# A change to a kernel

A Trainium2 kernel in raw Bass. Each change is traced through the code before it is run; then its result is given, and at the end why.

## The inputs

From the reference program:

~~~python
kernel_name = 'mk_rec_standalone_d1_rec_r8_42b6b2'
_drawn_inputs = setup_inputs
def setup_inputs(seed: int=0):
    np.random.seed(seed)
    _w = jnp.asarray
    def _rec_inputs():
        import jax
        import jax.numpy as jnp
        _rk = jax.random.key(seed)
        r_x = -0.000520686 + 1.00062 * jax.random.normal(jax.random.fold_in(_rk, 1), (2048, 32, 32), jnp.float32)
        return r_x
    r_x = _rec_inputs()
    def _L0_rec_setup():
        import jax, jax.numpy as jnp
        import numpy as np
        def _cin(x, Ws, bs):
            B, F, D = x.shape
            h = x
            directs = []
            n_layers = len(Ws)
            for i, (W, b) in enumerate(zip(Ws, bs)):
                O = W.shape[0]
                H = h.shape[1]
                z = jnp.einsum('bhd,bmd,ohm->bod', h, x, W.reshape(O, H, F))
                z = jax.nn.relu(z + b[None, :, None])
                if i < n_layers - 1:
                    half = O // 2
                    h, direct = (z[:, :half, :], z[:, half:, :])
                else:
                    direct = z
                directs.append(direct)
            out = jnp.concatenate(directs, axis=1)
            return jnp.sum(out, axis=-1)
        key = jax.random.key(seed)
        ks = jax.random.split(key, 4)
        B, F, D = (256, 32, 32)
        x = jax.random.normal(ks[0], (B, F, D), dtype=jnp.float32)
        W0 = jax.random.normal(ks[1], (128, 32 * F), dtype=jnp.float32) * 0.05
        W1 = jax.random.normal(ks[2], (128, 64 * F), dtype=jnp.float32) * 0.05
        W2 = jax.random.normal(ks[3], (1, 64 * F), dtype=jnp.float32) * 0.05
        return {'x': x, 'W0': W0, 'b0': jnp.zeros((128,), jnp.float32), 'W1': W1, 'b1': jnp.zeros((128,), jnp.float32), 'W2': W2, 'b2': jnp.zeros((1,), jnp.float32)}
    _L0_rec_all = _L0_rec_setup()
    _L0_rec_in = {k: v for k, v in _L0_rec_all.items() if k in ('W0', 'b0', 'W1', 'b1', 'W2', 'b2')}
    del _L0_rec_all
    return {'r_x': r_x, 'L0_rec_W0': _L0_rec_in['W0'], 'L0_rec_b0': _L0_rec_in['b0'], 'L0_rec_W1': _L0_rec_in['W1'], 'L0_rec_b1': _L0_rec_in['b1'], 'L0_rec_W2': _L0_rec_in['W2'], 'L0_rec_b2': _L0_rec_in['b2']}
def setup_inputs(seed=0):
    import zlib
    import numpy as np
    out = dict(_drawn_inputs(seed))
    spreads = {'L0_rec_b0': (0.0, 0.1), 'L0_rec_b1': (0.0, 0.1)}
    factors = {}
    for name, (base, spread) in spreads.items():
        noise = np.random.default_rng([zlib.crc32(name.encode()), seed]).standard_normal(out[name].shape)
        drawn = base * np.exp(spread * noise) if base else spread * noise
        out[name] = jnp.asarray(drawn.astype(out[name].dtype))
    for name, factor in factors.items():
        out[name] = (out[name] * factor).astype(out[name].dtype)
    return out
~~~

## The kernel

This version passes the check below.

~~~python
from contextlib import ExitStack
import concourse.bass as bass
from concourse import mybir
F32 = mybir.dt.float32
F32R = mybir.dt.float32r
ALU = mybir.AluOpType
RELU = mybir.ActivationFunctionType.Relu
COPY = mybir.ActivationFunctionType.Copy
AX_X = mybir.AxisListType.X
P = 128
Q = 32
BUFS = 4
def cin_kernel(nc, r_x, W0, b0, W1, b1, W2, b2, out):
    B, F, D = r_x.shape
    O = W0.shape[0]
    H = O // 2
    C = 512
    CB = C // D
    NC = B // CB
    NT = F // 4
    HI_LAG = 2
    XQ_LAG = 4
    G = 16
    T0 = 4
    CQ = C // 4
    UNITS = [(0, 0, 4, "pool"), (1, 0, 4, "pool"), (0, 4, 4, "dve"), (1, 4, 2, "pool"), (1, 6, 2, "pool")]
    NU = len(UNITS)
    NS = sum(how is not None for *_, how in UNITS)
    FIRST = [sum(u[2] for u in UNITS[:n]) for n in range(NU + 1)]
    NTS = FIRST[NS]
    MADE = [0, 2, 1, 3, 4]
    ORDER_ACT = ["layer 2", 0, 2, 1, "x", "16", "layer 1", 3, 4, "h"]
    ZPOS = 1
    VPOS = None
    UPOS = 0
    TAKEN = [0, 4, 2, 1, 3]
    def tiles(n):
        return slice(FIRST[n], FIRST[n + 1])
    def parts(n):
        return [slice(t, t + 2) for t in range(FIRST[n], FIRST[n + 1], 2)]
    assert F == Q and D == Q and O == P and NC % BUFS == 0 and NC > 2 * BUFS
    with ExitStack() as ctx:
        def sb(name, shape, dtype=F32):
            return ctx.enter_context(nc.sbuf_tensor(name, shape, dtype))
        def ps(name, shape):
            return ctx.enter_context(nc.psum_tensor(name, shape, F32))
        def sem(name):
            return ctx.enter_context(nc.semaphore(name))
        x4 = sb("x4", [P, C])
        xlo = sb("xlo", [P, BUFS, T0, C])
        xhi = sb("xhi", [P, 2, NT - T0, C])
        xq = sb("xq", [P, 2, CQ])
        prod0 = sb("prod0", [P, T0, C])
        xa = sb("xa", [P, C])
        xb = sb("xb", [P, C])
        prod16 = sb("prod16", [P, C])
        prod16r = sb("prod16r", [P, C], F32R)
        prod1 = sb("prod1", [P, 2 * NT, C])
        prodh = sb("prodh", [P, NTS, C], F32R)
        prodl = sb("prodl", [P, NTS, C], F32R)
        h2 = sb("h2", [P, C // 2])
        direct = sb("direct", [P, BUFS, C])
        v = sb("v", [P, CQ])
        zlast = sb("zlast", [P, B // 4])
        sums = sb("sums", [P, B])
        prod1flat = prod1[:, :, :].rearrange("p t n -> p (t n)")
        w0raw = prod1flat[:, 0:F * F]
        w1raw = prod0[:, :, :].rearrange("p t n -> p (t n)")
        wdbl = prod1flat[:, F * F:F * F + 3 * F * (2 * F + 1)].rearrange("p (n k) -> p n k", n=3)
        w16flat = prod1flat[:, 0:BUFS * (P + G)]
        w16 = w16flat.rearrange("p (k s) -> p k s", s=P + G)
        outT = prod1flat[:, 0:B // P * (O + 1)].rearrange("p (g k o) -> p g k o", k=4, o=O + 1)
        W = F * F + 3 * F * (2 * F + 1)
        w1rot = sums[:, 0:2 * F * F].rearrange("p (a r i) -> p a r i", a=2, i=F)
        w0rot = prod1flat[:, W:W + (F // 2 + 1) * F].rearrange("p (r i) -> p r i", i=F)
        w0T = sb("w0T", [P, T0, O])
        w16h = sb("w16h", [P, BUFS, O], F32R)
        w16l = sb("w16l", [P, BUFS, O], F32R)
        w1Th = sb("w1Th", [P, NTS, O], F32R)
        w1Tl = sb("w1Tl", [P, NTS, O], F32R)
        w2s = sb("w2s", [P, 2 * F])
        small = sb("biases_and_qsel", [P, 7])
        b0s, b1s, b2s = (small[:, n:n + 1] for n in range(3))
        ident = sb("ident", [P, P])
        qsel = small[:, 3:7]
        z0 = ps("z0", [P, C])
        z1 = [ps(f"z1_{i}", [P, C]) for i in range(2)]
        h1 = [[ps("ha_0", [P, C]), ps("ha_1", [P, C])], [ps("hb", [P, C])] * 2]
        xps = ps("xps", [P, C])
        uz = ps("uz", [P, C])
        u = uz[:, 0:CQ]
        zT = uz[:, CQ:CQ + 4]
        s_w0 = sem("w0_in")
        s_w1 = sem("w1_in")
        s_w = sem("small_weights_in")
        s_w1d = sem("w1_doubled")
        s_first = sem("chunk0_written")
        s_cst0 = sem("const_cleared")
        s_cst = sem("const_ready")
        s_prep = sem("weights_step")
        s_wrot = sem("weights_rotated")
        s_tr = sem("weights_transposed")
        s_trc = sem("weights_copied")
        s_wl = sem("weights_low")
        s_slab = sem("slab_written")
        s_x = [sem(f"x_ready{i}") for i in range(BUFS)]
        s_xq = [sem(f"xq_ready{i}") for i in range(2)]
        s_xhi = [sem(f"x_upper_ready{i}") for i in range(2)]
        s_xps = sem("x_in_psum")
        s_p0 = sem("prod0_ready")
        s_x16 = sem("x_pairs_ready")
        s_p16 = sem("prod16_ready")
        s_h16 = sem("prod16_high_ready")
        s_l16 = sem("prod16_low_ready")
        s_z0 = sem("z0_done")
        s_h = sem("h_ready")
        s_z0r = sem("z0_read")
        s_p1 = [sem(f"prod1_ready{n}") for n in range(NU)]
        s_hi = [sem(f"high_ready{n}") for n in range(NS)]
        s_lo = [sem(f"low_ready{n}") for n in range(NS)]
        s_used = [sem(f"prod1_used{n}") for n in range(NU)]
        s_h2 = sem("h2_ready")
        s_z1r = sem("z1_read")
        s_u = sem("u_done")
        s_v = sem("v_ready")
        s_zT = sem("zT_done")
        s_zl = sem("zlast_ready")
        s_sum = sem("sums_ready")
        s_ot = sem("out_transposed")
        s_otc = sem("out_copied")
        s_out = sem("out_written")
        xrows = nc.dram_tensor("x_rows", [2 * F, B * D], F32).ap()
        slab_in = r_x.rearrange("(s b) f d -> s f b d", b=BUFS * CB)
        def slab_rows(i):
            return xrows[:, bass.ds(i * BUFS * C, BUFS * C)].rearrange("f (b d) -> f b d", d=D)
        def windows(cols):
            (row, _), run = cols.ap
            return bass.AP(cols.tensor, cols.offset, [[row, F], [4 * row, T0], run])
        def rotated_x(k, t0, count):
            return xlo[:, k, t0:t0 + count, :] if t0 < T0 else xhi[:, k % 2, t0 - T0:t0 - T0 + count, :]
        outd = out.rearrange("(g p k) o -> p g k o", p=P, k=4)
        block = ctx.enter_context(nc.Block())
        def chunks(eng, first, step):
            for c in range(first, BUFS):
                step(c, c)
            with eng.Fori(1, NC // BUFS - 1) as i:
                for k in range(BUFS):
                    step(i * BUFS + k, k)
            for c in range(NC - BUFS, NC):
                step(c, c % BUFS)
        def known(c):
            return isinstance(c, int)
        def wait_from(eng, s, c, first, per, value):
            if not known(c) or c >= first:
                eng.wait_ge(s, value)
        def w1v(n):
            return w1raw[:, F * F * n:F * F * (n + 1)].rearrange("o (h m) -> o h m", m=F)
        def doubled(n):
            return wdbl[:, n, 0:2 * F * F].rearrange("o (h m) -> o h m", m=2 * F)
        def rotated(n, count):
            return wdbl[:, n, :].rearrange("o (h r) -> o r h", r=2 * F + 1)[:, 0:count, :]
        def low_half(eng, part):
            return eng.tensor_tensor(prodl[:, part, :], prod1[:, part, :], prodh[:, part, :].bitcast(F32),
                                     ALU.subtract)
        LOWS = [len(parts(n)) if UNITS[n][3] == "pool" else 1 for n in range(NS)]
        @block.sync
        def _(sp):
            def copy_slab(i):
                for half in range(2):
                    sp.dma_start(slab_rows(i)[F * half:F * half + F], slab_in[i]).then_inc(s_slab, 16)
            def copy_samples(a, b, done):
                for half in range(2):
                    sp.dma_start(slab_rows(0)[F * half:F * half + F, a:b], slab_in[0][:, a:b]).then_inc(done, 16)
            def load(c, k):
                if not known(c) or c >= BUFS:
                    sp.wait_ge(s_xps, c)
                if not known(c) or c >= HI_LAG:
                    load_hi(c - HI_LAG, (k - HI_LAG) % 2)
                if k == 0 and not (known(c) and c == 0):
                    load_pairs(c)
                for q in range(4):
                    sp.dma_start(xlo[Q * q:Q * q + Q, k, :, :],
                                 windows(xrows[q:q + F, bass.ds(c * C, C)])).then_inc(s_x[k], 16)
                if known(c) and 1 <= c < BUFS:
                    sp.wait_ge(s_xps, c)
                cols = xrows[0:F, bass.ds(c * C, C)]
                sp.dma_start(x4[:, :], cols.unsqueeze(0).broadcast_to([4, F, C])).then_inc(s_x[k], 16)
                if not known(c) or c >= XQ_LAG:
                    load_xq(c - XQ_LAG, (k - XQ_LAG) % 2)
            def load_hi(c, k):
                for q in range(4):
                    sp.dma_start(xhi[Q * q:Q * q + Q, k, :, :],
                                 windows(xrows[4 * T0 + q:4 * T0 + q + F, bass.ds(c * C, C)])).then_inc(s_xhi[k], 16)
            def load_pairs(c):
                for dst, row in ((xa, 0), (xb, G)):
                    src = xrows[row:row + G, bass.ds(c * C, BUFS * C)].rearrange("i (k n) -> k i n", n=C)
                    for half in range(2):
                        sp.dma_start(dst[P // 2 * half:P // 2 * half + P // 2, :], src).then_inc(s_x16, 16)
            def load_xq(c, k):
                cols = xrows[0:F, bass.ds(c * C, C)].rearrange("f (a j n) -> j a f n", a=2, j=2)
                for j in range(2):
                    sp.dma_start(xq[2 * Q * j:2 * Q * j + 2 * Q, k, :], cols[j]).then_inc(s_xq[k], 16)
            def slab(i, last=False):
                sp.wait_ge(s_slab, 32 * i + 32)
                if not last:
                    copy_slab(i + 1)
                for k in range(BUFS):
                    load(i * BUFS + k, k)
            copy_samples(0, CB, s_first)
            sp.wait_ge(s_first, 32)
            load(0, 0)
            copy_samples(CB, BUFS * CB, s_slab)
            sp.wait_ge(s_slab, 32)
            load_pairs(0)
            for k in range(1, BUFS):
                load(k, k)
            copy_slab(1)
            with sp.Fori(1, NC // BUFS - 1) as i:
                slab(i)
            slab(NC // BUFS - 1, last=True)
            sp.wait_ge(s_xps, NC)
            load_hi(NC - 2, 0)
            sp.wait_ge(s_p1[MADE[-1]], NC - 2)
            load_hi(NC - 1, 1)
            for c in range(NC - XQ_LAG, NC):
                sp.wait_ge(s_v, c - 1)
                load_xq(c, c % 2)
            sp.wait_ge(s_otc, 2)
            sp.dma_start(outd, outT[:, :, :, :]).then_inc(s_out, 16)
            sp.wait_ge(s_out, 16)
        XDMAS = 5
        @block.gpsimd
        def _(pool):
            nc.gpsimd.memset(w2s[:], 0.0).then_inc(s_cst, 1)
            nc.gpsimd.memset(ident[:], 0.0).then_inc(s_cst0, 1)
            nc.gpsimd.memset(qsel, 0.0).then_inc(s_cst0, 1)
            pool.wait_ge(s_cst0, 2)
            nc.gpsimd.affine_select(out=ident[:], in_=ident[:], compare_op=ALU.not_equal, fill=1.0, base=0,
                                    pattern=[[-1, P]], channel_multiplier=1).then_inc(s_cst, 1)
            for q in range(4):
                pool.wait_ge(s_cst, q + 2)
                nc.gpsimd.memset(qsel[Q * q:Q * q + Q, q:q + 1], 1.0).then_inc(s_cst, 1)
            def step(c, k):
                for n in MADE:
                    if UNITS[n][3] == "pool":
                        for j, part in enumerate(parts(n)):
                            pool.wait_ge(s_hi[n], LOWS[n] * c + j + 1)
                            low_half(nc.gpsimd, part).then_inc(s_lo[n], 1)
            chunks(pool, 0, step)
        ORDER = [(ab, t0 + j) for ab, t0, count, _ in UNITS for j in range(count)]
        GROUPS = 2 * NT // 4
        SPLIT_OF = [max(0, min(4, NTS - 4 * g)) for g in range(GROUPS)]
        def z1_tiles(g, a, b):
            return z1[g % 2][:, P * a:P * b].rearrange("p (t o) -> p t o", o=O)
        @block.tensor
        def _(pe):
            pe.wait_ge(s_cst, 6)
            pe.wait_ge(s_wrot, 1)
            for t in range(T0):
                mm = nc.tensor.transpose(z1[0][:, P * t:P * t + P],
                                         w0rot[:, 4 * t:4 * t + 4, :].rearrange("o r i -> o (r i)"), ident[:])
            mm.then_inc(s_tr, 1)
            for k in range(BUFS):
                mm = nc.tensor.transpose(z1[1][:, P * k:P * k + P], w16flat[:, P * k:P * k + P], ident[:])
            mm.then_inc(s_tr, 1)
            pe.wait_ge(s_wrot, 2)
            for g in range(GROUPS):
                pe.wait_ge(s_trc, g + 1)
                if g >= 1:
                    pe.wait_ge(s_wl, g)
                for j in range(4):
                    ab, t = ORDER[4 * g + j]
                    mm = nc.tensor.transpose(z1[g % 2][:, P * j:P * j + P],
                                             w1rot[:, ab, 4 * t:4 * t + 4, :].rearrange("o r i -> o (r i)"), ident[:])
                mm.then_inc(s_tr, 1)
            pe.wait_ge(s_trc, 2 + GROUPS)
            pe.wait_ge(s_wl, GROUPS + 1)
            def layer0(c, k):
                if not known(c) or c >= 1:
                    pe.wait_ge(s_z0r, c)
                pe.wait_ge(s_p0, c + 1)
                for t in range(T0):
                    nc.tensor.matmul(z0[:, :], w0T[:, t, :], prod0[:, t, :], start=(t == 0), stop=False)
                pe.wait_ge(s_l16, c // BUFS + 1 if known(c) else turn16[0])
                nc.tensor.matmul(z0[:, :], w16h[:, k, :], prod16r[:, :], start=False, stop=False)
                nc.tensor.matmul(z0[:, :], w16l[0:P // 2, k, :], prod16r[0:P // 2, :], start=False,
                                 stop=True).then_inc(s_z0, 1)
            def unit(z, n, first, last):
                for t in range(FIRST[n], FIRST[n + 1]):
                    if n < NS:
                        passes = ((w1Th[:, t, :], prodh[:, t, :]), (w1Th[:, t, :], prodl[:, t, :]),
                                  (w1Tl[:, t, :], prodh[:, t, :]))
                    else:
                        passes = ((w1T[:, t - NTS, :], prod1[:, t, :]),)
                    for m, (w, p) in enumerate(passes):
                        mm = nc.tensor.matmul(z, w, p, start=first and t == FIRST[n] and m == 0,
                                              stop=last and t == FIRST[n + 1] - 1 and m == len(passes) - 1)
                mm.then_inc(s_used[n], 1)
            def layer1(c, k):
                if not known(c) or c >= 2:
                    pe.wait_ge(s_z1r, c - 1)
                for m, n in enumerate(TAKEN):
                    pe.wait_ge(*((s_lo[n], LOWS[n] * (c + 1)) if n < NS else (s_p1[n], c + 1)))
                    unit(z1[k % 2][:, :], n, m == 0, m == NU - 1)
                    if m == ZPOS and (not known(c) or c + 2 < NC):
                        turn16[0] = c0[0] + 1 if k + 2 < BUFS else c0[0] + 2
                        layer0(c + 2, (k + 2) % BUFS)
                    if m == UPOS and (not known(c) or c >= 2):
                        layer2_u(c - 2, (k - 2) % BUFS)
            def layer2_u(c, k):
                pe.wait_ge(s_h2, c + 1)
                if not known(c) or c >= 1:
                    pe.wait_ge(s_zl, c)
                for j in range(2):
                    mm = nc.tensor.matmul(u[H * j:H * j + H, :], w2s[:, :], h2[:, CQ * j:CQ * j + CQ],
                                          start=True, stop=True)
                mm.then_inc(s_u, 1)
            def layer2_sum(c, k):
                pe.wait_ge(s_v, c + 1)
                nc.tensor.matmul(zT, v[:, :], qsel[:, :], start=True, stop=True).then_inc(s_zT, 1)
            def step(c, k):
                layer1(c, k)
                if not known(c) or c >= 2:
                    layer2_sum(c - 2, (k - 2) % BUFS)
            turn16 = [None]
            c0 = [0]
            layer0(0, 0)
            layer0(1, 1)
            for c in range(BUFS):
                step(c, c)
            with pe.Fori(1, NC // BUFS - 1) as i:
                c0[0] = i
                for k in range(BUFS):
                    step(i * BUFS + k, k)
            for c in range(NC - BUFS, NC):
                step(c, c % BUFS)
            for c in range(NC - 2, NC):
                layer2_u(c, c % BUFS)
                layer2_sum(c, c % BUFS)
            pe.wait_ge(s_sum, NC)
            sv = sums[:, :].rearrange("o (g p k) -> o g k p", p=P, k=4)
            banks = [z1[0], z1[1], h1[0][0], h1[0][1]]
            for g in range(B // (4 * P)):
                for k in range(4):
                    mm = nc.tensor.transpose(banks[g][:, P * k:P * k + P], sv[:, g, k, :], ident[:])
            mm.then_inc(s_ot, 1)
            pe.wait_ge(s_zl, NC)
            for g in range(B // (4 * P)):
                mm = nc.tensor.matmul(uz[:, 4 * g:4 * g + 4], zlast[:, P * g:P * g + P], qsel[:, :], start=True,
                                      stop=True)
            mm.then_inc(s_ot, 1)
        @block.scalar
        def _(act):
            def copy_x(c, k):
                act.wait_ge(s_x[k], turns[0] * 16 * XDMAS if turns[0] is not None else (c // BUFS + 1) * 16 * XDMAS)
                if not known(c) or c >= 1:
                    act.wait_ge(s_p0, c)
                nc.scalar.copy(xps[:, :], x4[:, :]).then_inc(s_xps, 1)
            turns = [None]
            act.dma_start(w0raw, W0).then_inc(s_w0, 16)
            act.dma_start(w1raw, W1).then_inc(s_w1, 16)
            act.dma_start(b0s[:, :], b0.rearrange("(o a) -> o a", a=1)).then_inc(s_w, 16)
            act.wait_ge(s_cst, 1)
            for half in range(2):
                act.dma_start(w2s[H * half:H * half + H, F * half:F * half + F],
                              W2.rearrange("a (h m) -> (a h) m", m=F)).then_inc(s_w, 16)
            act.dma_start(b1s[:, :], b1.rearrange("(o a) -> o a", a=1)).then_inc(s_w, 16)
            act.dma_start(b2s[:, :], b2.rearrange("(o a) -> o a", a=1).broadcast_to([P, 1])).then_inc(s_w, 16)
            act.wait_ge(s_w1, 16)
            for r in range(2):
                nc.scalar.copy(doubled(2)[:, :, F * r:F * r + F], w1v(1)).then_inc(s_w1d, 1)
            act.wait_ge(s_tr, 1)
            nc.scalar.copy(w0T[:, :, :].rearrange("p t o -> p (t o)"), z1[0][:, :]).then_inc(s_trc, 1)
            act.wait_ge(s_tr, 2)
            nc.scalar.copy(w16h[:, :, :], z1_tiles(1, 0, BUFS)).then_inc(s_trc, 1)
            copy_x(0, 0)
            for g in range(GROUPS):
                act.wait_ge(s_tr, g + 3)
                n = SPLIT_OF[g]
                if n:
                    cp = nc.scalar.copy(w1Th[:, 4 * g:4 * g + n, :], z1_tiles(g, 0, n))
                cp.then_inc(s_trc, 1)
            def round_unit(c, n):
                act.wait_ge(s_p1[n], c + 1)
                if not known(c) or c >= 1:
                    act.wait_ge(s_used[n], c)
                for part in parts(n):
                    nc.scalar.copy(prodh[:, part, :], prod1[:, part, :]).then_inc(s_hi[n], 1)
            def after0(c, k):
                act.wait_ge(s_z0, c + 1)
                for ab in range(2):
                    back = 2 - ab
                    if not known(c) or c >= back:
                        act.wait_ge(s_p1[last_made[ab]], c - back + 1)
                    if ab == 0:
                        for half in range(2):
                            last = nc.scalar.activation(h1[0][k % 2][H * half:H * half + H, :], z0[0:H, :], RELU,
                                                        bias=b0s[0:H, :])
                    else:
                        for q in range(4):
                            s = Q * ((q + 1) % 2)
                            last = nc.scalar.activation(h1[1][k % 2][Q * q:Q * q + Q, :], z0[s:s + Q, :], RELU,
                                                        bias=b0s[s:s + Q, :])
                    last.then_inc(s_h, 1)
                if not known(c) or c >= BUFS:
                    act.wait_ge(s_sum, c - BUFS + 1)
                nc.scalar.activation(direct[0:H, k, :], z0[H:O, :], RELU, bias=b0s[H:O, :]).then_inc(s_z0r, 1)
            def round16(g):
                act.wait_ge(s_p16, g + 1)
                if not known(g) or g >= 1:
                    act.wait_ge(s_z0, g * BUFS)
                nc.scalar.copy(prod16r[:, :], prod16[:, :]).then_inc(s_h16, 1)
            last_made = [[n for n in MADE if UNITS[n][0] == ab][-1] for ab in range(2)]
            def after1(c, k):
                act.wait_ge(s_used[TAKEN[-1]], c + 1)
                if not known(c) or c >= 1:
                    act.wait_ge(s_u, c)
                z = z1[k % 2]
                for half in range(2):
                    last = nc.scalar.activation(h2[H * half:H * half + H, :],
                                                z[0:H, C // 2 * half:C // 2 * (half + 1)], RELU, bias=b1s[0:H, :])
                last.then_inc(s_h2, 1)
                nc.scalar.activation(direct[H:O, k, :], z[H:O, :], RELU, bias=b1s[H:O, :]).then_inc(s_z1r, 1)
            def after2(c, k):
                act.wait_ge(s_zT, c + 1)
                nc.scalar.activation(zlast[:, bass.ds(4 * c, 4)].rearrange("p (a j) -> p j a", a=2),
                                     zT.rearrange("p (j a) -> p j a", a=2), RELU, bias=b2s[:, :]).then_inc(s_zl, 1)
            def step(c, k):
                for what in ORDER_ACT:
                    if what == "layer 1" and (not known(c) or c >= 1):
                        after1(c - 1, (k - 1) % BUFS)
                    elif what == "layer 2" and (not known(c) or c >= 3):
                        after2(c - 3, (k - 3) % BUFS)
                    elif what == "x" and (not known(c) or c + 2 < NC):
                        if not known(c):
                            turns[0] = c0[0] + 1 if k + 2 < BUFS else c0[0] + 2
                        copy_x(c + 2, (k + 2) % BUFS)
                    elif what == "16" and k == BUFS - 2 and not (known(c) and c + 2 >= NC):
                        round16(c0[0] + 1 if not known(c) else c // BUFS + 1)
                    elif what == "h" and (not known(c) or c + 1 < NC):
                        after0(c + 1, (k + 1) % BUFS)
                    elif isinstance(what, int):
                        round_unit(c, what)
            c0 = [None]
            act.wait_ge(s_w, 16 * 5)
            copy_x(1, 1)
            round16(0)
            after0(0, 0)
            for c in range(BUFS):
                step(c, c)
            with act.Fori(1, NC // BUFS - 1) as i:
                c0[0] = i
                for k in range(BUFS):
                    step(i * BUFS + k, k)
            turns[0] = None
            for c in range(NC - BUFS, NC):
                step(c, c % BUFS)
            after2(NC - 3, (NC - 3) % BUFS)
            after1(NC - 1, (NC - 1) % BUFS)
            after2(NC - 2, (NC - 2) % BUFS)
            after2(NC - 1, (NC - 1) % BUFS)
            act.wait_ge(s_ot, 2)
            nc.scalar.copy(outT[:, :, :, O:O + 1], uz[:, 0:B // P].rearrange("p (g k a) -> p g k a", k=4, a=1)
                           ).then_inc(s_otc, 1)
        @block.vector
        def _(dve):
            dve.wait_ge(s_w0, 16)
            w0v = w0raw.rearrange("o (h m) -> o h m", m=F)
            for r in range(2):
                nc.vector.tensor_tensor(doubled(0)[:, :, F * r:F * r + F], w0v, w0v.rearrange("o h m -> o m h"),
                                        ALU.add).then_inc(s_prep, 1)
            dve.wait_ge(s_prep, 2)
            nc.vector.tensor_copy(w0rot[:, :, :], rotated(0, F // 2 + 1)).then_inc(s_prep, 1)
            dve.wait_ge(s_prep, 3)
            nc.vector.tensor_scalar(w0rot[:, 0, :], w0rot[:, 0, :], 0.5, None, ALU.mult)
            nc.vector.memset(w16[:, :, :], 0.0).then_inc(s_prep, 1)
            dve.wait_ge(s_prep, 4)
            for half in range(2):
                last = nc.vector.tensor_copy(w16[:, :, P // 2 * half:P // 2 * half + G],
                                             w0rot[:, F // 2:F // 2 + 1, 0:G].broadcast_to([P, BUFS, G]))
            last.then_inc(s_wrot, 1)
            dve.wait_ge(s_w1, 16)
            for r in range(2):
                nc.vector.tensor_copy(doubled(1)[:, :, F * r:F * r + F], w1v(0)).then_inc(s_prep, 1)
            dve.wait_ge(s_prep, 6)
            dve.wait_ge(s_w1d, 2)
            for ab in range(2):
                for par in range(2):
                    last = nc.vector.tensor_copy(w1rot[:, ab, par::2, :], rotated(1 + (par + ab) % 2, F)[:, par::2, :])
            last.then_inc(s_wrot, 1)
            def layer0(c, k):
                dve.wait_ge(s_x[k], turns(c) * 16 * XDMAS)
                if not known(c) or c >= 1:
                    dve.wait_ge(s_z0, c)
                dve.wait_ge(s_xps, c + 1)
                nc.vector.tensor_tensor(prod0[:, :, :], xps[:, :].unsqueeze(1).broadcast_to([P, T0, C]),
                                        xlo[:, k, :, :], ALU.mult).then_inc(s_p0, 1)
            def layer1(c, k):
                for n in MADE:
                    ab, t0, count, how = UNITS[n]
                    dve.wait_ge(s_h, 2 * c + ab + 1)
                    if n == [m for m in MADE if UNITS[m][1] >= T0][0]:
                        dve.wait_ge(s_xhi[k % 2], 64 * (c // 2 + 1 if known(c) else 2 * base[0] + k // 2 + 1))
                    if VPOS == n and (not known(c) or c >= 2):
                        layer2(c - 2, (k - 2) % BUFS)
                        reduce(c - 2, (k - 2) % BUFS)
                    if not known(c) or c >= 1:
                        dve.wait_ge(s_lo[n], LOWS[n] * c)
                    nc.vector.tensor_tensor(prod1[:, tiles(n), :],
                                            h1[ab][k % 2][:, :].unsqueeze(1).broadcast_to([P, count, C]),
                                            rotated_x(k, t0, count), ALU.mult).then_inc(s_p1[n], 1)
                for n in range(NS):
                    if UNITS[n][3] == "dve":
                        dve.wait_ge(s_hi[n], len(parts(n)) * (c + 1))
                        low_half(nc.vector, tiles(n)).then_inc(s_lo[n], 1)
            def layer2(c, k):
                dve.wait_ge(s_u, c + 1)
                dve.wait_ge(s_xq[k % 2], 32 * (c // 2 + 1) if known(c) else 32 * (2 * (base[0] - (k >= BUFS - 2)) + k // 2 + 1))
                if not known(c) or c >= 1:
                    dve.wait_ge(s_zT, c)
                nc.vector.tensor_tensor(v[:, :], u, xq[:, k % 2, :], ALU.mult).then_inc(s_v, 1)
            def reduce(c, k):
                dve.wait_ge(s_z1r, c + 1)
                nc.vector.tensor_reduce(sums[:, bass.ds(c * CB, CB)],
                                        direct[:, k, :].rearrange("o (b d) -> o b d", d=D), AX_X,
                                        ALU.add).then_inc(s_sum, 1)
            index = [None]
            base = [None]
            def turns(c):
                return c // BUFS + 1 if known(c) else index[0]
            def step(c, k):
                more = k == BUFS - 2 and not (known(c) and c + 2 >= NC)
                g = c // BUFS + 1 if known(c) else base[0] + 1
                if not known(c) or c + 1 < NC:
                    layer0(c + 1, (k + 1) % BUFS)
                if more:
                    product16(g)
                layer1(c, k)
                if more:
                    low16(g)
                if VPOS is None and (not known(c) or c >= 2):
                    layer2(c - 2, (k - 2) % BUFS)
                    reduce(c - 2, (k - 2) % BUFS)
            def product16(g):
                dve.wait_ge(s_x16, 64 * (g + 1))
                nc.vector.tensor_tensor(prod16[:, :], xa[:, :], xb[:, :], ALU.mult).then_inc(s_p16, 1)
            def low16(g):
                dve.wait_ge(s_h16, g + 1)
                half = slice(P // 2, P)
                nc.vector.tensor_tensor(prod16r[half, :], prod16[half, :], prod16r[half, :].bitcast(F32),
                                        ALU.subtract).then_inc(s_l16, 1)
            dve.wait_ge(s_trc, 2)
            nc.vector.tensor_tensor(w16l[:, :, :], z1_tiles(1, 0, BUFS), w16h[:, :, :].bitcast(F32),
                                    ALU.subtract).then_inc(s_wl, 1)
            layer0(0, 0)
            product16(0)
            for g in range(GROUPS):
                dve.wait_ge(s_trc, g + 3)
                n = SPLIT_OF[g]
                nc.vector.tensor_tensor(w1Tl[:, 4 * g:4 * g + n, :], z1_tiles(g, 0, n),
                                        w1Th[:, 4 * g:4 * g + n, :].bitcast(F32), ALU.subtract).then_inc(s_wl, 1)
            low16(0)
            for c in range(BUFS):
                step(c, c)
            with dve.Fori(1, NC // BUFS - 1) as i:
                for k in range(BUFS):
                    base[0] = i
                    index[0] = i + 1 if k < BUFS - 1 else i + 2
                    step(i * BUFS + k, k)
            for c in range(NC - BUFS, NC):
                step(c, c % BUFS)
            for c in range(NC - 2, NC):
                layer2(c, c % BUFS)
                reduce(c, c % BUFS)
            dve.wait_ge(s_ot, 1)
            for g, bank in enumerate([z1[0], z1[1], h1[0][0], h1[0][1]]):
                last = nc.vector.tensor_copy(outT[:, g, :, 0:O], bank[:, :].rearrange("p (k o) -> p k o", k=4))
            last.then_inc(s_otc, 1)
_INS = ['r_x', 'L0_rec_W0', 'L0_rec_b0', 'L0_rec_W1', 'L0_rec_b1', 'L0_rec_W2', 'L0_rec_b2']
def kernel(**inputs):
    import numpy as _np
    import concourse.bacc as _bacc
    from concourse import mybir as _mybir
    from concourse.bass_utils import run_bass_kernel_spmd as _run
    nc = _bacc.Bacc("TRN2", target_bir_lowering=False, num_devices=1)
    arrays, args = {}, []
    for name in _INS:
        a = _np.ascontiguousarray(inputs[name])
        arrays[f"in_{name}_dram"] = a
        args.append(nc.dram_tensor(f"in_{name}_dram", a.shape, _mybir.dt.from_np(a.dtype), kind="ExternalInput").ap())
    shape = (inputs['r_x'].shape[0], inputs['L0_rec_W0'].shape[0] + 1)
    args.append(nc.dram_tensor("out_0_dram", shape, _mybir.dt.float32, kind="ExternalOutput").ap())
    cin_kernel(nc, *args)
    r = _run(nc, [arrays], core_ids=[0])
    return r.results[0]["out_0_dram"]
~~~

## The check

Each version is built for the chip and then run in the instruction-level simulator with its race detector on. The run must end, and the outputs must be finite and agree with the reference within bounds. A version can fail by a data race, a semaphore race, a deadlock, NaN or inf, wrong values, a read of memory that it has not written, or a refusal by the build. The simulator fills memory that was never written with NaN and refuses most reads of bytes that still belong to an earlier tile. The race detector takes semaphore waits and drains, with what follows from them, as order. Queue order serves between TensorE's matmuls and transposes, except in the row-tile case below; on another engine it does not order a compute instruction's write after an earlier compute instruction's read, whatever the distance. It also counts as data races, when nothing orders them, two engines on one PSUM bank and 32-partition quadrant, reads included; two matmuls from different row tiles of one tiling mode into one bank and quadrant; and two Pool instructions in which different Q7 cores both read or both write the same 16 partitions, the cores being counted from each operand's start partition. A wait on an engine's compute instruction covers its earlier compute instructions. Most reads of SBUF or PSUM bytes last written under another tensor's name are refused, padding included.

## Change 1, to the kernel above

~~~diff
--- before.py
+++ after.py
@@ -29,7 +29,7 @@
     FIRST = [sum(u[2] for u in UNITS[:n]) for n in range(NU + 1)]
     NTS = FIRST[NS]
     MADE = [0, 2, 1, 3, 4]
-    ORDER_ACT = ["layer 2", 0, 2, 1, "x", "16", "layer 1", 3, 4, "h"]
+    ORDER_ACT = [0, 2, 1, "x", "16", 3, "h", "layer 1", "layer 2", 4]
     ZPOS = 1
     VPOS = None
     UPOS = 0
~~~

### Trace

1. The diff has one hunk. `ORDER_ACT` goes from `["layer 2", 0, 2, 1, "x", "16", "layer 1", 3, 4, "h"]` to `[0, 2, 1, "x", "16", 3, "h", "layer 1", "layer 2", 4]`. It reorders ScalarE's program within each step. The moved calls are `after2` (zT, zlast, s_zT, s_zl), `after1` (z1, h2, direct upper half, s_used[3], s_u, s_h2, s_z1r), `after0` (z0, h1, direct lower half, s_z0, s_h, s_z0r) and `round_unit(c, 4)` (prodh, s_p1[4], s_hi[4]). No shape or operand changes.

2. Does "h" before round 4 starve anything? `after0(c+1)` waits `s_z0 >= c+2` and, for ab=1, `s_p1[4] >= c+1`, since `last_made = [2, 4]`. VectorE makes unit 4 of chunk c after `s_h >= 2c+2` and `s_lo[4] >= c * LOWS[4]`, and that low half needs only round 4 of chunk c-1. PE issues `layer0(c+1)` inside `layer1(c-1)`, after units 0 and 4 of chunk c-1. Round 4 of chunk c-1 ended step c-1, so this part advances.

3. Trips c=0 and c=1. At c=0, `after0(1)` needs `s_z0 >= 2`, from the `layer0(1, 1)` issued before PE's loop, and `s_p1[4] >= 1`; both arrive. "layer 1" and "layer 2" are skipped. At c=1, `after0(2)` needs layer0(2) in PE's `layer1(0)`, which needs unit 4 of chunk 0, rounded at the end of step 0. `after1(0)` needs `s_used[3] >= 1`; unit 3 was rounded in step 0, and there is no s_u wait because its c is 0.

4. Trip c=2. `round16(1)` waits `s_p16 >= 2`, made by VectorE in its step 2 before layer1, and `s_z0 >= 4`, from PE's `layer1(1)`. Unit 4 of chunk 1 was rounded at the end of step 1, so that closes. `after1(1)` waits `s_u >= 1`. `layer2_u(0)` is issued in PE's `layer1(2)` after unit 0 (UPOS = 0), and waits `s_h2 >= 1`, given by `after1(0)`. Its s_zl wait is skipped at c=0. This trip advances.

5. Trip c=3, up to "h". Rounds 0, 2 and 1 of chunk 3, `copy_x(5)` and round 3 have their producers. `after0(4)` needs `s_z0 >= 5`, from layer0(4) in PE's `layer1(2)`, whose units 0 and 4 of chunk 2 were rounded in step 2. PE then finishes `layer1(2)`, passes `layer2_sum(0)` once VectorE's `layer2(0)` gives `s_v >= 1`, and enters `layer1(3)` with `s_z1r >= 2` met by `after1(1)`.

6. Is "layer 2" after "layer 1" harmless at c=3? ScalarE now reaches `after1(2)`: `act.wait_ge(s_used[TAKEN[-1]], c + 1)` asks for 3 and is met. Then `act.wait_ge(s_u, c)` asks for s_u >= 2. The second increment of s_u is `layer2_u(1)`, called from PE's `layer1(3)` after unit 0. It runs `pe.wait_ge(s_h2, 2)`, met by `after1(1)`, and then `pe.wait_ge(s_zl, c)` with c=1, asking for s_zl >= 1.

7. Who raises s_zl first? Only `after2` increments it, and `after2(0)` runs in ScalarE's step 3, as the guard `c >= 3` states. In the new list it stands behind `after1(2)`. ScalarE therefore waits for `layer2_u(1)` on PE, and PE waits for `after2(0)`, which is later in ScalarE's own stream. The Trainium skill's PSUM page says the ScalarE queue is strict FIFO, so `after2(0)` cannot pass the blocked wait. With the old list "layer 2" led the step, so s_zl reached 1 before the s_u wait.

8. Can another path break the cycle? The other `after2` calls are in later steps or after the loops. `layer2_u` has no other call for chunk 1, since the tail calls it only for NC-2 and NC-1. Both waits are unconditional here: the s_u test `c >= 1` is true for 2, and the s_zl test is true for 1. The general form repeats: `after1(c-1)` needs s_u >= c-1, `layer2_u(c-2)` needs s_zl >= c-2, and `after2(c-3)` sits behind.

9. Does an unordered access come first? In steps 0 to 2 the moved writes carry their own waits: hb is rewritten after `s_p1[4]`, prodh after `s_used[n]`, h2 after `s_u`, and z1 is read after `s_used[3]`. VectorE's sums wait on s_z1r and PE's z0 reuse waits on s_z0r. Nothing in those steps leaned on the old order.

10. The cycle at c=3 is certain on every schedule, with no earlier fault found. The forecast is a deadlock between ScalarE's s_u wait and PE's s_zl wait.

Verdict before the run: it deadlocks (chance of passing: 2 in 100).

### Result

The version deadlocked.

~~~text
DeadlockException: Deadlock detected!
simulate(): machine quiescent with 30 timeline(s) still parked — deadlock:
  core 0 I-1725: parked on SemWait { wait: SyncWait { sync_type: semaphore, id: 152, ant_name: Some("u_done"), wait_mode: sem_ge_imm, wait_value: Some(2), wait_reg: None }, receive_overhead_ns: 8 }
  core 0 I-2240: parked on SemWait { wait: SyncWait { sync_type: semaphore, id: 152, ant_name: Some("u_done"), wait_mode: sem_ge_imm, wait_value: Some(2), wait_reg: None }, receive_overhead_ns: 11 }
  core 0 I-2640: parked on SemWait { wait: SyncWait { sync_type: semaphore, id: 121, ant_name: Some("x_in_psum"), wait_mode: sem_ge_reg, wait_value: None, wait_reg: Some("SP_tmp_299") }, receive_overhead_ns: 0 }
  core 0 I-495: parked on SemWait { wait: SyncWait { sync_type: semaphore, id: 139, ant_name: Some("high_ready4"), wait_mode: sem_ge_imm, wait_value: Some(4), wait_reg: None }, receive_overhead_ns: 35 }
  core 0 I-896: parked on SemWait { wait: SyncWait { sync_type: semaphore, id: 155, ant_name: Some("zlast_ready"), wait_mode: sem_ge_imm, wait_value: Some(1), wait_reg: None }, receive_overhead_ns: 29 }
[cut]
~~~

## Trying a fix

Step 7 found this fault. The waits on "u_done" for 2 and "zlast_ready" for 1 are its `after1(2)` and `layer2_u(1)`. A repair by the order of the list must run `after2(c-3)` before `after1(c-1)`; swapping the two list entries does so and keeps "h" ahead of both and of round 4.

~~~diff
--- before.py
+++ after.py
@@ -30,5 +30,5 @@
     NTS = FIRST[NS]
     MADE = [0, 2, 1, 3, 4]
-    ORDER_ACT = [0, 2, 1, "x", "16", 3, "h", "layer 1", "layer 2", 4]
+    ORDER_ACT = [0, 2, 1, "x", "16", 3, "h", "layer 2", "layer 1", 4]
     ZPOS = 1
     VPOS = None
~~~

At step 3, `after2(0)` needs only `layer2_sum(0)`, issued in PE's step 2, so s_zl reaches 1, `layer2_u(1)` runs and `after1(2)` passes; later steps repeat this. The risk is round 4 behind `after1(c-1)`, but `layer2_u(c-2)` stands right after unit 0, before unit 4. `after0(c+1)` needs s_sum only for chunk c-3, reduced in VectorE's step c-1. Buffer reuse keeps its waits, so a hidden second fault looks unlikely. Chance of passing: 93 in 100.

The patched version passed the check.

The run confirms that the order in the patch completes and passes the check; the patched version was not run on a chip. The patch cures the fault and keeps "h" and both "layer" calls ahead of round 4. It gives up only the change's placing of "layer 1" before "layer 2". "layer 2" at the front of the list, as before the change, would also break the cycle. The try ties "`u_done` for 2" to `after1(2)` alone; two timelines are parked there, and the other fits VectorE's `layer2(1)`.

## Why change 1 failed

The deciding rule: a wait blocks every later instruction of its own stream, so an increment that another engine needs before it can satisfy that wait must not stand behind it. The original list had "layer 2" first, which protected the `s_u` wait. The Trainium skill's PSUM page calls ScalarE's queue strict FIFO, so a chip would hang too (not run).

The trace in hindsight. Steps 6 and 7 decided it, and they hold. The result bears out steps 2 to 5: the values parked belong to chunk 3's step, so the earlier trips advanced with "h" before 4. The patched version keeps that order and passes. Steps 2 and 5 left out two waits of `after0(4)`: `s_sum >= 1`, which `reduce(0)` in VectorE's step 2 meets, and for ab=0 `s_p1[2] >= 3`, which VectorE's `layer1(2)` meets. No step rested on left-out lines.

To carry over. When a per-step order list of a software-pipelined engine is rearranged, list for each moved call the semaphores it raises, and check whether a call now ahead of it waits on another engine that needs one of them first; trace the first trips, and at least up to the first one where all guards are on.
